# A change to a kernel

A Trainium2 kernel in raw Bass. Each change is traced through the code before it is run; then its result is given, and at the end why.

## The inputs

From the reference program:

~~~python
kernel_name = 'mk_conv_seq_d2_conv_nchw256_e588f0'
~~~

The reference program's inputs, by name, type and shape:

~~~text
x: float32 [8, 256, 128, 128]
L0_conv_pw1_w: float32 [256, 256]
L0_conv_pw1_b: float32 [256]
L0_conv_fc1_w: float32 [512, 256]
L0_conv_fc1_b: float32 [512]
L0_conv_fc2_w: float32 [256, 512]
L0_conv_fc2_b: float32 [256]
L0_conv_off_w: float32 [6, 256]
L0_conv_off_b: float32 [6]
L0_conv_dw3: float32 [256, 1, 3, 3]
L0_conv_dw5: float32 [256, 1, 5, 5]
L0_conv_dw7: float32 [256, 1, 7, 7]
L0_conv_pw_w: float32 [256, 768]
L0_conv_pw_b: float32 [256]
L1_conv_w_in: float32 [16, 256]
L1_conv_w_out: float32 [256, 16]
~~~

## The kernel

This version passes the check below. Parts that the changes do not touch are left out, as marked.

~~~python
from contextlib import ExitStack
import numpy as np
import concourse.bass as bass
from concourse import mybir
F32 = mybir.dt.float32
F16 = mybir.dt.float16
ALU = mybir.AluOpType
ACT = mybir.ActivationFunctionType
AX = mybir.AxisListType
P = 128
B, C = 8, 256
KH = C // P
PIX = P * P
ROWS = 4
CHUNK = ROWS * P
NCH = P // ROWS
XSLOTS = 4
PAD = 3
YP = P + 2 * PAD
TAP_ROWS = [(0, 3), (-1, 3), (1, 3), (-2, 2), (2, 2), (-3, 1), (3, 1)]
TSLOTS = sum(k for _, k in TAP_ROWS)
TCOLS = TSLOTS * P
PERIOD = 8
VCH = 4
NV = P // VCH
HID = 2 * C
M = 16
NBINS = 180
OUT3 = 3 * P
OHU = 16
NOH = P // OHU
PW_SCALE = 64.0
SATURATED = 16.63553
XQ = 3 * NCH
FD, FA = 38, 3
LP, LA, LD = 30, 18, 75
def build(nc, t):
    with ExitStack() as ctx:
        def sb(name, shape, dt=F32):
            return ctx.enter_context(nc.sbuf_tensor(name, shape, dt))
        def sem(name):
            return ctx.enter_context(nc.semaphore(name))
        names = ["w1T", "b1col", "fc1b", "fc2bB", "offT", "offbB", "pwT", "pwb", "winT",
                 "dft_fwd", "dft_c", "dft_s", "dft_ns", "inv_cs", "inv_nsc", "inv_c", "inv_ns",
                 "ident", "lower", "theta", "gain_lo", "gain_d", "high16", "band", "istap", "binrow", "centers"]
        k = {}
        for name in names:
            src = t[name]
            k[name] = sb("k_" + name, list(src.shape), F16 if name == "band" else F32)
        b1h = sb("b1h", [1, CHUNK], F16)
        b1l = sb("b1l", [1, CHUNK], F16)
        ones16 = sb("ones16", [P, P], F16)
        ones = sb("ones", [P, P])
        wo16 = sb("wo16", [3 * M, C], F16)
        wol = sb("wol", [3 * M, C], F16)
        zeros16 = sb("zeros16", [1, NBINS], F16)
        arena = sb("arena", [P, 2 * P * YP], F16)
        hT = [arena[:, i * P * YP:(i + 1) * P * YP].rearrange("p (c y) -> p c y", y=YP) for i in range(2)]
        work2 = sb("work2", [P, 2 * 2 * TCOLS + 4 * OUT3 * 2], F16)
        toep = [[work2[:, (2 * u + h) * TCOLS:(2 * u + h + 1) * TCOLS] for h in range(2)] for u in range(2)]
        gst0 = 4 * TCOLS
        gst = [work2[:, gst0 + 2 * OUT3 * s:gst0 + 2 * OUT3 * (s + 1)].bitcast(F32) for s in range(4)]
        MP = M * P
        f1 = work2[:, 0:4 * MP].bitcast(F32).rearrange("p (m c) -> p m c", m=M)
        mag_a = work2[:, 0:2 * MP].bitcast(F32)
        mag_b = work2[:, 2 * MP:4 * MP].bitcast(F32)
        gn = work2[:, 0:8 * P].bitcast(F32).rearrange("p (i u) -> p i u", i=4)
        bins = work2[0:1, 4 * MP:4 * MP + 14 * (NBINS + 2)].bitcast(F32).rearrange("p (i b) -> p i b", i=7)
        b1row = work2[0:1, 0:2 * CHUNK].bitcast(F32)
        woT = work2[0:3 * M, 2 * CHUNK:2 * CHUNK + 2 * C].bitcast(F32)
        G = ROWS * OUT3
        work3 = sb("work3", [P, 8 * G], F16)
        gl = [work3[:, 2 * G * g:2 * G * (g + 1)].bitcast(F32) for g in range(2)]
        gh = [work3[:, 4 * G + G * g:4 * G + G * (g + 1)] for g in range(2)]
        glo = [work3[:, 6 * G + G * g:6 * G + G * (g + 1)] for g in range(2)]
        f2 = work3[:, 0:4 * MP].bitcast(F32).rearrange("p (r m u) -> p r m u", r=2, m=M)
        FC = 2 * KH * HID
        fc1T = work3[:, 4 * MP:4 * MP + FC].bitcast(F32).rearrange("p (h o) -> p h o", h=KH)
        fc2T = work3[:, 4 * MP + FC:4 * MP + 2 * FC].bitcast(F32).rearrange("p (h o) -> p h o", h=HID // P)
        at = [0]
        def temp(*shape):
            size = int(np.prod(shape))
            a = work3[:, at[0]:at[0] + 2 * size].bitcast(F32)
            at[0] += 2 * size
            return a.rearrange("p (a b) -> p a b", a=shape[0]) if len(shape) == 2 else a
        hidb, g2b, pwm = temp(HID // P, P), temp(KH, P), temp(3, C)
        z, zm, gt, eq, zd = temp(C), temp(C), temp(C), temp(C), temp(P)
        assert at[0] <= 4 * MP
        work4 = sb("work4", [P, 2 * MP], F16)
        xproj = work4[:, :].bitcast(F32).rearrange("p (m y) -> p m y", m=M)
        enh_hl = work4[:, :].rearrange("p (t m x) -> p t m x", t=2, m=M)
        onehot = [sb(f"onehot{i}", [P, OHU, NBINS], F16) for i in range(2)]
        enh_in = [sb(f"enh_in{i}", [3 * M, 2 * CHUNK], F16) for i in range(2)]
        vbase = [sb(f"vbase{i}", [P, VCH, TSLOTS, PERIOD]) for i in range(2)]
        vsum = sb("vsum", [P, VCH, TSLOTS, PERIOD])
        vhl = [[sb(f"v{'hl'[h]}{i}", [P, VCH, TSLOTS, PERIOD], F16) for h in range(2)] for i in range(2)]
        xr = [sb(f"xr{s}", [P, KH, CHUNK]) for s in range(XSLOTS)]
        yst = [sb(f"yst{s}", [P, KH, CHUNK]) for s in range(2)]
        relu_out = sb("relu_out", [P, 2, CHUNK], F16)
# ... lines 100 to 117 left out
        R = sb("R", [P, TSLOTS])
# ... lines 119 to 130 left out
        ps = [ctx.enter_context(nc.psum_tensor(f"ps{i}", [P, 512], F32)) for i in range(8)]
        g_dram = nc.dram_tensor("conv_out", [P, P, OUT3], F32, kind="Internal").ap()
        y_dram = nc.dram_tensor("block_out", [KH, P, PIX], F32, kind="Internal").ap()
        e_dram = nc.dram_tensor("enhanced", [2 * M, P, P], F16, kind="Internal").ap()
        x_in_d, out_d = t["x"], t["out"]
        consts_in = sem("consts_in")
        setup = sem("setup")
        x_in = [sem(f"x_in{s}") for s in range(XSLOTS)]
        x_used = sem("x_used")
        ha_ready, ha_out = sem("ha_ready"), sem("ha_out")
        hb_ready, hi_done, lo_done = sem("hb_ready"), sem("hi_done"), sem("lo_done")
        fc_pe, fc_act, fc_dve = sem("fc_pe"), sem("fc_act"), sem("fc_dve")
        v_in = [sem(f"v_in{i}") for i in range(2)]
        v_step = sem("v_step")
        t_ready = sem("t_ready")
        conv_ready, conv_out = sem("conv_ready"), sem("conv_out")
        g_out = [sem(f"g_out{s}") for s in range(4)]
        g_in = [sem(f"g_in{s}") for s in range(2)]
        gh_done, glo_done = sem("gh_done"), sem("glo_done")
        xb_done, pw_ready = sem("xb_done"), sem("pw_ready")
        y_out = [sem(f"y_out{s}") for s in range(2)]
        xp_ready, xp_out = sem("xp_ready"), sem("xp_out")
        oh_in = [sem(f"oh_in{i}") for i in range(2)]
        ms_done, hist_done = sem("ms_done"), sem("hist_done")
        fcw_in = sem("fcw_in")
        l_pe, l_act, l_dve = sem("l_pe"), sem("l_act"), sem("l_dve")
        e_out, e_in = sem("e_out"), [sem(f"e_in{i}") for i in range(2)]
        mix_ready, mix_out = sem("mix_ready"), sem("mix_out")
        passed = {e: sem("passed_" + e) for e in ("sp", "pool", "dve", "pe")}
        SETUP = 13
        CX, C2, CV = XSLOTS, 2, 2 * VCH
        XI = 16 * XQ // XSLOTS
        XI1 = 16 * NCH // XSLOTS
        YI = 16 * NCH
        J4 = NCH // 4
        VS = 3 * NV
        block = ctx.enter_context(nc.Block())
        @block.sync
        def _(sp):
            for name in names:
                sp.dma_start(k[name][:], t[name]).then_inc(consts_in, 16)
            sp.dma_start(b1row, t["b1row"]).then_inc(consts_in, 16)
            sp.dma_start(woT, t["woT"]).then_inc(consts_in, 16)
            def load_x(n, phase, j, s):
                sp.wait_ge(x_used, n * XQ + j * 4 + (phase * NCH + 1 + s))
                src = x_in_d[bass.ds(n, 1), :, :, bass.ds((j * 4 + s) * CHUNK, CHUNK)].rearrange("n h p x -> p (n h) x")
                sp.dma_start(xr[s][:], src).then_inc(x_in[s], 16)
            def phase_a(n, onehots):
                sp.wait_ge(pw_ready, n * NCH + C2)
                sp.sem_inc(passed["sp"], 1)
                sp.dma_start(fc1T, t["fc1T"]).then_inc(fcw_in, 16)
                sp.dma_start(fc2T, t["fc2T"]).then_inc(fcw_in, 16)
                with sp.Fori(0, J4 // 2) as jj:
                    for i in range(2):
                        if onehots:
                            load_onehot(n, jj, i)
                        for s in range(XSLOTS):
                            sp.wait_ge(hb_ready, n * NCH + jj * 8 + (4 * i + s + 1))
                            sp.sem_inc(passed["sp"], 1)
                            load_x(n, 0, jj * 2 + i, s)
                sp.wait_ge(hb_ready, n * NCH + (NCH + CX))
                sp.wait_ge(x_used, n * XQ + (CX + NCH))
                sp.sem_inc(passed["sp"], 1)
            def load_onehot(n, jj, i):
                sp.wait_ge(hist_done, (n - 1) * NOH + jj * 2 + (i + 1))
                sp.sem_inc(passed["sp"], 1)
                sp.dma_start(onehot[i][:], t["onehot"][:, bass.ds((jj * 2 + i) * OHU, OHU), :]).then_inc(oh_in[i], 16)
            def load_enhanced(j, i):
                px = bass.ds((j * 4 + 2 * i) * CHUNK, 2 * CHUNK)
                sp.dma_start(enh_in[i][0:2 * M, :], e_flat[:, px]).then_inc(e_in[i], 16)
                sp.dma_start(enh_in[i][2 * M:3 * M, :], e_flat[0:M, px]).then_inc(e_in[i], 16)
            def load_y(n, j, s):
                sp.wait_ge(x_used, n * XQ + j * 4 + (NCH + 1 + s))
                sp.sem_inc(passed["sp"], 1)
                sp.dma_start(xr[s][:], y_dram[:, :, bass.ds((j * 4 + s) * CHUNK, CHUNK)].rearrange("h p x -> p h x"))\
                    .then_inc(x_in[s], 16)
            def store_out(n, j, s):
                sp.wait_ge(x_used, n * XQ + j * 4 + (NCH + CX + 1 + s))
                sp.sem_inc(passed["sp"], 1)
                sp.dma_start(out_d[bass.ds(n - 1, 1), :, :, bass.ds((j * 4 + s) * CHUNK, CHUNK)]
                             .rearrange("n h p x -> p (n h) x"), yst[s % 2][:]).then_inc(y_out[s % 2], 16)
            def start_mix(n):
                for i in range(2):
                    sp.wait_ge(y_out[i], (n - 1) * YI + (YI // 2 + 16))
                    sp.sem_inc(passed["sp"], 1)
                for s in range(4):
                    load_y(n, 0, s)
                sp.wait_ge(l_dve, (n - 1) * LD + LD)
                sp.wait_ge(l_act, (n - 1) * LA + LA)
                sp.sem_inc(passed["sp"], 1)
                sp.dma_start(e_dram.rearrange("m y x -> y m x"), enh_hl.rearrange("p t m x -> p (t m) x"))\
                    .then_inc(e_out, 16)
                sp.wait_ge(e_out, (n - 1) * 16 + 16)
                sp.sem_inc(passed["sp"], 1)
                for i in range(2):
                    load_enhanced(0, i)
            def mix_group(n, j, s, more):
                store_out(n, j, s)
                if more:
                    load_y(n, j + 1, s)
                    if s % 2:
                        sp.wait_ge(mix_ready, (n - 1) * NCH + j * 4 + (s + 1))
                        sp.sem_inc(passed["sp"], 1)
                        load_enhanced(j + 1, s // 2)
            def conv_group(n, j, g):
                for s in range(4):
                    sp.wait_ge(conv_out, n * P + j * 16 + (4 * g + s + 1 + C2))
                    sp.dma_start(g_dram[bass.ds(j * 16 + (4 * g + s), 1)].rearrange("c y f -> (c y) f"), gst[s])\
                        .then_inc(g_out[s], 16)
            def phase_c(n, mix):
                if mix:
                    start_mix(n)
                with sp.Fori(0, J4 - 1) as j:
                    for g in range(4):
                        conv_group(n, j, g)
                        if mix:
                            mix_group(n, j, g, True)
                for g in range(4):
                    conv_group(n, J4 - 1, g)
                    if mix:
                        mix_group(n, J4 - 1, g, False)
            def phase_d(n):
                for s in range(4):
                    sp.wait_ge(g_out[s], n * (16 * P // 4) + 16 * (P // 4 + 1))
                sp.wait_ge(x_used, n * XQ + (CX + 2 * NCH))
                sp.sem_inc(passed["sp"], 1)
                def load_d(j, s):
                    sp.wait_ge(glo_done, n * NCH + j * 4 + (s + 1))
                    sp.sem_inc(passed["sp"], 1)
                    sp.dma_start(gl[s % 2].rearrange("p (y f) -> p y f", y=ROWS),
                                 g_dram[:, bass.ds((j * 4 + s) * ROWS, ROWS), :]).then_inc(g_in[s % 2], 16)
                    load_x(n, 2, j, s)
                def store_y(j, s):
                    sp.wait_ge(x_used, n * XQ + j * 4 + (s + 1 + 2 * NCH + CX))
                    sp.sem_inc(passed["sp"], 1)
                    sp.dma_start(y_dram[:, :, bass.ds((j * 4 + s) * CHUNK, CHUNK)].rearrange("h p x -> p h x"),
                                 yst[s % 2][:]).then_inc(y_out[s % 2], 16)
                load_d(0, 0)
                load_d(0, 1)
                with sp.Fori(0, J4 - 1) as j:
                    for s in range(4):
                        load_d(j + (s + 2) // 4, (s + 2) % 4)
                        store_y(j, s)
                for s in range(4):
                    if s < 2:
                        load_d(J4 - 1, s + 2)
                    store_y(J4 - 1, s)
            e_flat = e_dram.rearrange("m y x -> m (y x)")
            phase_a(0, False)
            for s in range(XSLOTS):
                sp.sem_inc(x_in[s], XI1)
            phase_c(0, False)
            phase_d(0)
            with sp.Fori(1, B) as n:
                phase_a(n, True)
                phase_c(n, True)
                phase_d(n)
            with sp.Fori(0, NOH // 2) as jj:
                for i in range(2):
                    load_onehot(B, jj, i)
            for s in range(XSLOTS):
                sp.sem_inc(x_in[s], XI1)
            start_mix(B)
            with sp.Fori(0, J4 - 1) as j:
                for g in range(4):
                    mix_group(B, j, g, True)
            for g in range(4):
                mix_group(B, J4 - 1, g, False)
            for s in range(2):
                sp.wait_ge(y_out[s], 16 + B * YI)
        @block.gpsimd
        def _(pool):
            PL = nc.gpsimd
            pool.sem_inc(glo_done, C2)
            pool.sem_inc(v_step, 1)
            for h in range(2):
                PL.memset(hT[h][:, :, 0:PAD], 0.0).then_inc(setup, 1)
                PL.memset(hT[h][:, :, PAD + P:YP], 0.0).then_inc(setup, 1)
            def split_taps(n, c, i):
                step = n * VS + c * 6 + 3 * i
                pool.wait_ge(v_step, step + 1)
                pool.sem_inc(passed["pool"], 1)
                pool.dma_start(vbase[i][:], t["taps"][:, bass.ds((c * 2 + i) * VCH, VCH), :, :]).then_inc(v_in[i], 16)
                pool.wait_ge(v_in[i], n * (16 * NV // 2) + c * 16 + 16)
                PL.tensor_tensor(vsum[:], vbase[i][:], shifts[:].unsqueeze(1).to_broadcast([P, VCH, TSLOTS, PERIOD]),
                                 ALU.add).then_inc(v_step, 1)
                pool.wait_ge(t_ready, n * P + c * (2 * VCH) + (i * VCH + CV - VCH))
                pool.wait_ge(v_step, step + 2)
                pool.sem_inc(passed["pool"], 1)
                PL.tensor_copy(vhl[i][0][:], vsum[:]).then_inc(v_step, 1)
                pool.wait_ge(v_step, step + 3)
                PL.tensor_tensor(vhl[i][1][:], vsum[:], vhl[i][0][:], ALU.subtract).then_inc(v_step, 1)
            def add_block(n, j, s):
                pool.wait_ge(mix_out, (n - 1) * NCH + j * 4 + (s + 1 + C2))
                pool.wait_ge(x_in[s], n * XI + j * 16 + (XI1 + 16))
                PL.tensor_tensor(yst[s % 2][:], yst[s % 2][:], xr[s][:], ALU.add).then_inc(x_used, 1)
            def phase_c(n, mix):
                pool.wait_ge(fc_dve, n * FD + 32)
                pool.sem_inc(passed["pool"], 1)
                split_taps(n, 0, 0)
                split_taps(n, 0, 1)
                with pool.Fori(0, J4 - 1) as j:
                    for i in range(2):
                        split_taps(n, j * 2 + (i + 1), 0)
                        split_taps(n, j * 2 + (i + 1), 1)
                        if mix:
                            add_block(n, j, 2 * i)
                            add_block(n, j, 2 * i + 1)
                split_taps(n, NV // 2 - 1, 0)
                split_taps(n, NV // 2 - 1, 1)
                if mix:
                    for s in range(4):
                        add_block(n, J4 - 1, s)
            def phase_d(n):
                with pool.Fori(0, J4) as j:
                    for s in range(4):
                        pool.wait_ge(gh_done, n * NCH + j * 4 + (s + 1))
                        PL.tensor_tensor(glo[s % 2], gl[s % 2], gh[s % 2], ALU.subtract).then_inc(glo_done, 1)
            phase_c(0, False)
            phase_d(0)
            with pool.Fori(1, B) as n:
                phase_c(n, True)
                phase_d(n)
            with pool.Fori(0, J4) as j:
                for s in range(4):
                    add_block(B, j, s)
        @block.scalar
        def _(act):
            S = nc.scalar
            for s in range(4):
                act.sem_inc(g_out[s], 16)
            for s in range(2):
                act.sem_inc(y_out[s], 16)
            act.sem_inc(ha_out, C2)
            act.sem_inc(conv_out, C2)
            act.sem_inc(mix_out, C2)
            act.wait_ge(consts_in, 16 * (len(names) + 2))
            S.copy(b1h[:, :], b1row).then_inc(setup, 1)
            S.copy(wo16[:, :], woT).then_inc(setup, 1)
            act.wait_ge(setup, SETUP)
            def flat(ap):
                return ap.rearrange("p m c -> p (m c)")
            def phase_a(n):
                with act.Fori(0, NCH // 2) as j:
                    for s in range(2):
                        act.wait_ge(ha_ready, n * NCH + j * 2 + (s + 1))
                        act.wait_ge(ha_out, n * NCH + j * 2 + (s + 1))
                        S.activation(relu_out[:, s, :], ps[s][:, :], ACT.Relu, bias=k["b1col"][:, 1:2],
                                     accum_out=relu_hi[:, bass.ds(j * 2 + s, 1)]).then_inc(ha_out, 1)
                        act.wait_ge(hb_ready, n * NCH + j * 2 + (s + 1 + CX))
                        S.activation(
                            hT[0][:, :, bass.ds((j * 2 + s) * ROWS + PAD, ROWS)].rearrange("p c y -> p y c"),
                            ps[2 + s][:, :].rearrange("p (y c) -> p y c", y=ROWS), ACT.Relu).then_inc(hi_done, 1)
            def phase_b(n):
                act.wait_ge(fc_dve, n * FD + 25)
                S.activation(offt[:, :], off[:, :], ACT.Tanh).then_inc(fc_act, 1)
                act.wait_ge(fc_act, n * FA + 1)
                S.activation(th[:, 0:3], offt[:, 0:3], ACT.Tanh, scale=0.5).then_inc(fc_act, 1)
                S.activation(th[:, 3:6], offt[:, 3:6], ACT.Tanh).then_inc(fc_act, 1)
            def mix_group(n, j, g):
                act.wait_ge(mix_ready, (n - 1) * NCH + j * 4 + (g + 1))
                act.wait_ge(y_out[g % 2], (n - 1) * YI + j * 32 + (YI // 2 + 16 * (g // 2 + 1)))
                for h in range(KH):
                    ins = S.copy(yst[g % 2][:, h, :], ps[4 + 2 * (g % 2) + h][:, :])
                ins.then_inc(mix_out, 1)
            def phase_c(n, mix):
                with act.Fori(0, J4) as j:
                    for g in range(4):
                        for s in range(4):
                            act.wait_ge(conv_ready, n * P + j * 16 + (4 * g + s + 1 + C2))
                            act.wait_ge(g_out[s], n * (16 * P // 4) + j * 64 + 16 * (g + 1))
                            S.copy(gst[s], ps[s % 2][:, 0:OUT3]).then_inc(conv_out, 1)
                        if mix:
                            mix_group(n, j, g)
            def phase_d(n):
                with act.Fori(0, J4) as j:
                    for s in range(4):
                        g = s % 2
                        act.wait_ge(g_in[g], n * (16 * NCH // 2) + j * 32 + 16 * (s // 2 + 1))
                        act.wait_ge(pw_ready, n * NCH + j * 4 + (s + 1))
                        S.copy(gh[g], gl[g]).then_inc(gh_done, 1)
                        act.wait_ge(x_in[s], n * XI + j * 16 + (2 * XI1 + 16))
                        for h in range(KH):
                            S.activation(xr[s][:, h, :], xr[s][:, h, :], ACT.Identity,
                                         bias=k["pwb"][:, h:h + 1]).then_inc(xb_done, 1)
            def phase_e1(n):
                for g in range(0, 8, 2):
                    act.wait_ge(l_pe, n * LP + (g + 1))
                    S.copy(flat(f1[:, 2 * g:2 * g + 2, :]), ps[g % 4][:, :]).then_inc(l_act, 1)
                for g in range(4):
                    act.wait_ge(l_pe, n * LP + (9 + 2 * g))
                    S.copy(flat(f2[:, 0, 4 * g:4 * g + 4, :]), ps[4 + g % 2][:, :]).then_inc(l_act, 1)
                act.wait_ge(l_act, n * LA + 8)
                act.wait_ge(l_pe, n * LP + 16)
                S.activation(mag_a, flat(f2[:, 0, :, :]), ACT.Square).then_inc(l_act, 1)
                act.wait_ge(l_dve, n * LD + 10)
                S.activation(mag_b, mag_a, ACT.Sqrt).then_inc(l_act, 1)
            def phase_e2(n):
                for g in range(0, 8, 2):
                    act.wait_ge(l_pe, n * LP + (19 + g))
                    S.copy(flat(f1[:, 2 * g:2 * g + 2, :]), ps[g % 4][:, :]).then_inc(l_act, 1)
                for g in range(4):
                    act.wait_ge(l_pe, n * LP + (27 + g))
                    S.copy(flat(enh_hl[:, 0, 4 * g:4 * g + 4, :]), ps[4 + g % 3][:, :]).then_inc(l_act, 1)
            phase_a(0)
            phase_b(0)
            phase_c(0, False)
            phase_d(0)
            phase_e1(0)
            with act.Fori(1, B) as n:
                phase_a(n)
                phase_e2(n - 1)
                phase_b(n)
                phase_c(n, True)
                phase_d(n)
                phase_e1(n)
# ... lines 447 to 451 left out
        def _(dve):
            V = nc.vector
            dve.sem_inc(x_used, CX)
            dve.sem_inc(lo_done, C2)
            dve.sem_inc(t_ready, CV)
            dve.sem_inc(xp_out, C2)
            V.memset(ones[:, :], 1.0).then_inc(setup, 1)
            V.memset(ones16[:, :], 1.0).then_inc(setup, 1)
# ... lines 460 to 466 left out
            def flat(ap):
                return ap.rearrange("p m c -> p (m c)")
            def histogram_piece(n, jj, i):
                piece = magm[:, bass.ds((jj * 2 + i) * OHU, OHU)]
                dve.wait_ge(hist_done, n * NOH + jj * 2 + (i + 1))
                V.tensor_copy(ms[i][:, :, 0], piece).then_inc(ms_done, 1)
                dve.wait_ge(ms_done, n * (2 * NOH) + jj * 4 + (2 * i + 1))
                V.tensor_tensor(ms[i][:, :, 1], piece, ms[i][:, :, 0], ALU.subtract).then_inc(ms_done, 1)
# ... lines 475 to 491 left out
            def phase_b(n):
                steps = [0]
                def fc(ins):
                    steps[0] += 1
                    ins.then_inc(fc_dve, 1)
                    dve.wait_ge(fc_dve, n * FD + steps[0])
                def fc_products(i):
                    dve.wait_ge(fc_pe, n * 6 + i)
                dve.wait_ge(x_used, n * XQ + (CX + NCH))
                fc(V.tensor_reduce(xsum[:, :], xs[:, :, :], AX.X, ALU.add))
                dve.wait_ge(ha_out, n * NCH + (NCH + C2))
                fc(V.tensor_reduce(g2[:, 1:2], relu_hi[:, :], AX.X, ALU.add))
                fc_products(2)
# ... lines 505 to 536 left out
                for q, rows_q in (3, 3), (2, 2), (1, 2):
                    fc(V.tensor_copy(R[:, at:at + rows_q * q].rearrange("p (a q) -> p a q", q=q),
                                     rq[:, 0:q].unsqueeze(1).to_broadcast([P, rows_q, q])))
                    at += rows_q * q
                fc(V.tensor_tensor(shifts[:], R[:, :].unsqueeze(2).to_broadcast([P, TSLOTS, PERIOD]), k["istap"][:], ALU.mult))
                fc(V.tensor_scalar(sc[:, :], s1p[:, :], mask[:, 0:1], PW_SCALE, ALU.mult, ALU.mult))
                for q in range(3):
                    fc(V.tensor_scalar(pwm[:, q, :], k["pwT"][:, q, :], sc[:, q:q + 1], None, ALU.mult))
                fc(V.tensor_copy(pwh[:, :, :], pwm))
                fc(V.tensor_tensor(pwl[:, :, :], pwm, pwh[:, :, :], ALU.subtract))
                assert steps[0] == FD, steps
            def phase_c(n):
                dve.sem_inc(passed["dve"], 1)
                with dve.Fori(0, NV // 2) as c:
                    for i in range(2):
                        dve.wait_ge(v_step, n * VS + c * 6 + (3 * i + 4))
                        for ci in range(VCH):
                            u = ci % 2
                            dve.wait_ge(conv_ready, n * P + c * (2 * VCH) + (i * VCH + ci + 1))
                            for h in range(2):
                                ins = V.tensor_tensor(
                                    toep[u][h].rearrange("p (t a r) -> p t a r", t=TSLOTS, r=PERIOD),
                                    vhl[i][h][:, ci, :, :].unsqueeze(2).to_broadcast([P, TSLOTS, P // PERIOD, PERIOD]),
                                    k["band"][:].rearrange("p (a r) -> p a r", r=PERIOD).unsqueeze(1)
                                    .to_broadcast([P, TSLOTS, P // PERIOD, PERIOD]), ALU.mult)
                            ins.then_inc(t_ready, 1)
            def phase_d(n):
                def block_sum(j, s):
                    g = s % 2
                    dve.wait_ge(pw_ready, n * NCH + j * 4 + (s + 1 + C2))
                    dve.wait_ge(xb_done, n * (KH * NCH) + j * 8 + KH * (s + 1))
                    dve.wait_ge(y_out[g], n * YI + j * 32 + 16 * (s // 2 + 1))
                    dve.wait_ge(xp_ready, n * NCH + j * 4 + (s + 1))
                    for h in range(KH):
                        ins = V.scalar_tensor_tensor(out=yst[g][:, h, :], in0=ps[2 * g + h][:, :], scalar=1.0 / PW_SCALE,
                                                     in1=xr[s][:, h, :], op0=ALU.mult, op1=ALU.add)
                    ins.then_inc(x_used, 1)
                def project_out(j, s):
                    dve.wait_ge(xp_ready, n * NCH + j * 4 + (s + 1 + C2))
                    V.tensor_copy(xproj[:, :, bass.ds((j * 4 + s) * ROWS, ROWS)].rearrange("p m y -> p y m"),
                                  ps[4 + s % 2][:, 0:ROWS * M].rearrange("p (y m) -> p y m", y=ROWS)).then_inc(xp_out, 1)
                block_sum(0, 0)
                with dve.Fori(0, J4 - 1) as j:
                    for s in range(4):
                        block_sum(j + (s + 1) // 4, (s + 1) % 4)
                        project_out(j, s)
                for s in range(4):
                    if s < 3:
                        block_sum(J4 - 1, s + 1)
                    project_out(J4 - 1, s)
            done = [0]
            def st(n, ins):
                done[0] += 1
                ins.then_inc(l_dve, 1)
            def link(n, ins):
                st(n, ins)
                dve.wait_ge(l_dve, n * LD + done[0])
# ... lines 594 to 607 left out
            def phase_e2(n):
                done[0] = 12
                def ln(ins):
                    link(n, ins)
                dve.wait_ge(hist_done, n * NOH + (NOH + C2))
                ln(V.tensor_copy(h2[:, :], ps[4][0:2, 0:NBINS]))
                dve.wait_ge(l_pe, n * LP + 17)
                ln(V.tensor_copy(hp[:, 1:NBINS + 1], ps[5][0:1, 0:NBINS]))
                N = NBINS
# ... lines 617 to 620 left out
                BIG = 1.0e30
# ... lines 622 to 677 left out
                assert done[0] == LD, done
            phase_a(0, False)
            dve.wait_ge(x_used, CX + NCH)
            dve.sem_inc(x_used, NCH)
            phase_b(0)
# ... lines 683 to 685 left out
            with dve.Fori(1, B) as n:
                phase_a(n, True)
                phase_e2(n - 1)
                phase_b(n)
                phase_c(n)
                phase_d(n)
                phase_e1(n)
            with dve.Fori(0, NOH // 2) as jj:
                for i in range(2):
                    histogram_piece(B - 1, jj, i)
            dve.sem_inc(x_used, NCH)
            phase_e2(B - 1)
        @block.tensor
        def _(pe):
            T = nc.tensor
            pe.sem_inc(hb_ready, CX)
            pe.sem_inc(conv_ready, C2)
            pe.sem_inc(pw_ready, C2)
            pe.sem_inc(xp_ready, C2)
            pe.sem_inc(hist_done, C2)
            pe.wait_ge(setup, SETUP)
            def histogram_piece(n, jj, i):
                pe.wait_ge(ms_done, n * (2 * NOH) + jj * 4 + 2 * (i + 1))
                pe.wait_ge(oh_in[i], n * (16 * NOH // 2) + jj * 16 + 16)
                for u in range(OHU):
                    mm = T.matmul(ps[4][0:2, 0:NBINS], ms[i][:, u, :], onehot[i][:, u, :], start=False, stop=False,
                                  skip_group_check=True)
                mm.then_inc(hist_done, 1)
            def start_histogram():
                pe.sem_inc(passed["pe"], 1)
                T.matmul(ps[4][0:2, 0:NBINS], ones16[0:1, 0:2], zeros16[:, :], start=True, stop=False, skip_group_check=True)
            def phase_a(n, histogram):
                if histogram:
                    pe.wait_ge(ms_done, (n - 1) * (2 * NOH) + 2)
                    start_histogram()
                with pe.Fori(0, J4 // 2) as jj:
                    for i in range(2):
                        for s in range(4):
# ... lines 724 to 731 left out
                            for part in (b1h, b1l):
                                T.matmul(ps[2 + g][:, :], ones16[0:1, :], part[:, :], start=(part is b1h), stop=False,
                                         skip_group_check=True)
                            for r in range(ROWS):
                                for h in range(KH):
                                    mm = T.matmul(ps[2 + g][:, r * P:(r + 1) * P], xr[s][:, h, r * P:(r + 1) * P],
                                                  k["w1T"][:, h, 0:P], start=False, stop=(r == ROWS - 1 and h == KH - 1),
                                                  skip_group_check=True)
                            mm.then_inc(hb_ready, 1)
                        if histogram:
                            histogram_piece(n - 1, jj, i)
            def pixel_sums(chunk, first, last):
                for h in range(2):
                    mm = T.matmul(ps[7][0:1, :], ones16[:, 0:1], hT[h][:, :, bass.ds(chunk * ROWS + PAD, ROWS)],
                                  start=(first and h == 0), stop=(last and h == 1), skip_group_check=True)
                return mm
            def phase_b1(n):
                pe.wait_ge(lo_done, n * NCH + (NCH + C2))
                pe.sem_inc(passed["pe"], 1)
                pixel_sums(0, True, False)
                with pe.Fori(1, NCH - 1) as c:
                    pixel_sums(c, False, False)
                pixel_sums(NCH - 1, False, True).then_inc(fc_pe, 1)
            def phase_b2(n):
                pe.wait_ge(fcw_in, n * 32 + 32)
# ... lines 757 to 772 left out
                pe.wait_ge(fc_dve, n * FD + 20)
                T.matmul(ps[5][:, 6:7], s1row[:, :], ones[0:1, 0:1], start=True, stop=True).then_inc(fc_pe, 1)
                pe.wait_ge(fc_dve, n * FD + 24)
                for h in range(KH):
                    mm = T.matmul(ps[5][:, 8:14], g2b[:, h, :], k["offT"][:, h, :], start=(h == 0), stop=(h == KH - 1))
                mm.then_inc(fc_pe, 1)
            def mix_group(n, j, g):
                i = g // 2
                pe.wait_ge(e_in[i], (n - 1) * (32 * J4) + j * 32 + 32)
                pe.wait_ge(mix_out, (n - 1) * NCH + j * 4 + (g + 1))
                for h in range(KH):
                    mm = T.matmul(ps[4 + 2 * (g % 2) + h][:, :], wol[:, h * P:(h + 1) * P],
                                  enh_in[i][:, (g % 2) * CHUNK:(g % 2 + 1) * CHUNK], start=True, stop=True)
                mm.then_inc(mix_ready, 1)
            def phase_c(n, mix):
                with pe.Fori(0, J4) as j:
                    for c in range(16):
                        u = c % 2
                        pe.wait_ge(t_ready, n * P + j * 16 + (c + 1 + CV))
                        pe.wait_ge(conv_out, n * P + j * 16 + (c + 1))
                        col = 0
                        for i, (dy, q) in enumerate(TAP_ROWS):
                            for hd, hw in ((0, 0), (0, 1), (1, 0)):
                                mm = T.matmul(ps[u][:, 0:q * P],
                                              hT[hd][:, bass.ds(j * 16 + c, 1), PAD + dy:PAD + dy + P].rearrange("p c y -> p (c y)"),
                                              toep[u][hw][:, col:col + q * P],
                                              start=(i == 0 and hd + hw == 0), stop=(i == len(TAP_ROWS) - 1 and hd == 1),
                                              skip_group_check=True)
                            col += q * P
                        mm.then_inc(conv_ready, 1)
                        if mix and c % 4 == 3:
                            mix_group(n, j, c // 4)
            def phase_d(n):
                def pointwise(j, s):
                    g = s % 2
                    pe.wait_ge(glo_done, n * NCH + j * 4 + (s + 1 + C2))
                    pe.wait_ge(x_used, n * XQ + j * 4 + (s + CX + 2 * NCH - 1))
                    parts = [a.rearrange("p (y q x) -> p q y x", y=ROWS, q=3) for a in (gh[g], glo[g])]
                    for h in range(KH):
                        for i, (w, d) in enumerate(((pwh, 0), (pwl, 0), (pwh, 1))):
                            for q in range(3):
                                mm = T.matmul(ps[2 * g + h][:, :], w[:, q, h * P:(h + 1) * P], parts[d][:, q, :, :],
                                              start=(i == 0 and q == 0), stop=(i == 2 and q == 2))
                    mm.then_inc(pw_ready, 1)
                def project(j, s):
                    g = s % 2
                    pe.wait_ge(x_used, n * XQ + j * 4 + (s + 1 + CX + 2 * NCH))
                    pe.wait_ge(xp_out, n * NCH + j * 4 + (s + 1))
                    for r in range(ROWS):
                        for h in range(KH):
                            mm = T.matmul(ps[4 + g][:, r * M:(r + 1) * M], yst[g][:, h, r * P:(r + 1) * P], k["winT"][:, h, :],
                                          start=(h == 0), stop=(h == KH - 1))
                    mm.then_inc(xp_ready, 1)
                pe.wait_ge(fc_dve, n * FD + FD)
                pointwise(0, 0)
                with pe.Fori(0, J4 - 1) as j:
                    for s in range(4):
                        pointwise(j + (s + 1) // 4, (s + 1) % 4)
                        project(j, s)
                for s in range(4):
                    if s < 3:
                        pointwise(J4 - 1, s + 1)
                    project(J4 - 1, s)
            def phase_e1(n):
                pe.wait_ge(xp_out, n * NCH + (NCH + C2))
                for g in range(8):
                    if g >= 4:
                        pe.wait_ge(l_dve if g % 2 else l_act, n * (LD if g % 2 else LA) + ((g - 4) // 2 + 1))
                    for i in range(2):
                        mm = T.matmul(ps[g % 4][:, i * 2 * P:(i + 1) * 2 * P], xproj[:, 2 * g + i, :], k["dft_fwd"][:],
                                      start=True, stop=True)
                    mm.then_inc(l_pe, 1)
                pe.wait_ge(l_act, n * LA + 4)
                pe.wait_ge(l_dve, n * LD + 4)
                for g in range(4):
                    re, im = (f1[:, 4 * g:4 * g + 4, r * P:(r + 1) * P] for r in range(2))
                    if g >= 2:
                        pe.wait_ge(l_act, n * LA + (5 + g - 2))
                    T.matmul(ps[4 + g % 2][:, :], k["dft_c"][:], re, start=True, stop=False)
                    T.matmul(ps[4 + g % 2][:, :], k["dft_s"][:], im, start=False, stop=True).then_inc(l_pe, 1)
                    if g >= 2:
                        pe.wait_ge(l_dve, n * LD + (5 + g - 2))
                    T.matmul(ps[6 + g % 2][:, :], k["dft_c"][:], im, start=True, stop=False)
                    T.matmul(ps[6 + g % 2][:, :], k["dft_ns"][:], re, start=False, stop=True).then_inc(l_pe, 1)
            def phase_e2(n):
                pe.wait_ge(l_dve, n * LD + 51)
                pe.sem_inc(passed["pe"], 1)
                T.matmul(ps[6][:, 0:2], ones[0:1, :], pc[:, 8:10], start=True, stop=True).then_inc(l_pe, 1)
                pe.wait_ge(l_dve, n * LD + 67)
                for g in range(8):
                    if g >= 4:
                        pe.wait_ge(l_dve if g % 2 else l_act, n * (LD if g % 2 else LA) + ((68 if g % 2 else 11) + (g - 4) // 2))
                    for i in range(2):
                        m = 2 * g + i
                        T.matmul(ps[g % 4][:, i * 2 * P:(i + 1) * 2 * P], f2[:, 0, m, :], k["inv_cs"][:], start=True, stop=False)
                        mm = T.matmul(ps[g % 4][:, i * 2 * P:(i + 1) * 2 * P], f2[:, 1, m, :], k["inv_nsc"][:], start=False, stop=True)
                    mm.then_inc(l_pe, 1)
                pe.wait_ge(l_act, n * LA + 14)
                pe.wait_ge(l_dve, n * LD + 71)
                for g in range(4):
                    if g == 3:
                        pe.wait_ge(l_dve, n * LD + 72)
                    for i in range(4):
                        m = 4 * g + i
                        T.matmul(ps[4 + g % 3][:, i * P:(i + 1) * P], f1[:, m, 0:P], k["inv_c"][:], start=True, stop=False)
                        mm = T.matmul(ps[4 + g % 3][:, i * P:(i + 1) * P], f1[:, m, P:2 * P], k["inv_ns"][:], start=False, stop=True)
                    mm.then_inc(l_pe, 1)
            def histogram_sum(n):
                pe.wait_ge(l_dve, n * LD + 13)
                pe.sem_inc(passed["pe"], 1)
                T.matmul(ps[5][0:1, 0:NBINS], ones[0:2, 0:1], h2[:, :], start=True, stop=True).then_inc(l_pe, 1)
            phase_a(0, False)
            phase_b1(0)
# ... lines 886 to 915 left out
    step = (np.arange(NBINS, dtype=f) / f(NBINS)).astype(f)
# ... lines 917 to 927 left out
def tables():
    g = np.arange(P)
    a = 2 * np.pi * np.outer(g, g) / P
    c, s = np.cos(a), np.sin(a)
    out = {"dft_fwd": np.concatenate([c, -s], 1) / P, "dft_c": c, "dft_s": s, "dft_ns": -s,
           "inv_cs": np.concatenate([c, s], 1), "inv_nsc": np.concatenate([-s, c], 1), "inv_c": c / P, "inv_ns": -s / P,
           "ident": np.eye(P), "lower": (np.arange(C)[None, :] < g[:, None])}
    out = {name: np.ascontiguousarray(v, dtype=np.float32) for name, v in out.items()}
    out["band"] = (np.abs(g[:, None] - g[None, :]) <= PAD).astype(np.float16)
    out["istap"] = tap_rows([np.ones((P, 1, size, size), np.float32) for size in (7, 5, 3)])[:, 0]
    out.update(geometry())
    return out
def halves(a):
    return np.ascontiguousarray(np.swapaxes(a.reshape((-1, P) + a.shape[1:]), 0, 1))
def tap_rows(dws):
    padded = []
    for dw in dws:
        size = dw.shape[-1]
        full = np.zeros((P, 2 * PAD + 1, PERIOD), np.float32)
        m = PAD - size // 2
        full[:, m:m + size, m:m + size] = dw[:P, 0]
        padded.append(full)
    rows = np.stack([padded[q][:, PAD + dy] for dy, kinds in TAP_ROWS for q in range(kinds)], 1)
    index = (np.arange(P)[:, None] - np.arange(PERIOD)[None, :] + PAD) % PERIOD
    return np.ascontiguousarray(np.moveaxis(rows[:, :, index], 2, 0))
def kernel(**inputs):
# ... lines 954 to 959 left out
    arrays = {
        "x": a["x"].reshape(B, KH, P, PIX),
        "w1T": halves(a[L0 + "pw1_w"].T), "b1col": halves(a[L0 + "pw1_b"]),
        "b1row": np.tile(a[L0 + "pw1_b"][:P], ROWS)[None],
        "fc1T": halves(a[L0 + "fc1_w"].T), "fc1b": halves(a[L0 + "fc1_b"]),
        "fc2T": halves(a[L0 + "fc2_w"].T), "fc2bB": np.tile(a[L0 + "fc2_b"][None], (P, 1)),
        "offT": halves(a[L0 + "off_w"][order].T), "offbB": np.tile(a[L0 + "off_b"][order][None], (P, 1)),
        "pwT": np.transpose(pw, (2, 1, 0)), "pwb": halves(a[L0 + "pw_b"]),
        "winT": halves(a["L1_conv_w_in"].T), "woT": np.tile(a["L1_conv_w_out"].T, (3, 1)),
# ... lines 969 to 973 left out
    t = {name: nc.dram_tensor("in_" + name, v.shape, mybir.dt.from_np(v.dtype), kind="ExternalInput").ap()
         for name, v in arrays.items()}
    t["out"] = nc.dram_tensor("out", (B, KH, P, PIX), F32, kind="ExternalOutput").ap()
# ... lines 977 to 980 left out
~~~

## The check

Each version is built for the chip and then run in the instruction-level simulator with its race detector on. The run must end, and the outputs must be finite and agree with the reference within bounds. A version can fail by a data race, a semaphore race, a deadlock, NaN or inf, wrong values, a read of memory that it has not written, or a refusal by the build. The simulator fills memory that was never written with NaN and refuses most reads of bytes that still belong to an earlier tile.

## Change 1, to the kernel above

~~~diff
--- before.py
+++ after.py
@@ -22,6 +22,7 @@
 TCOLS = TSLOTS * P
 PERIOD = 8
 VCH = 4
+CR = 4
 NV = P // VCH
 HID = 2 * C
 M = 16
@@ -57,7 +58,6 @@
         arena = sb("arena", [P, 2 * P * YP], F16)
         hT = [arena[:, i * P * YP:(i + 1) * P * YP].rearrange("p (c y) -> p c y", y=YP) for i in range(2)]
         work2 = sb("work2", [P, 2 * 2 * TCOLS + 4 * OUT3 * 2], F16)
-        toep = [[work2[:, (2 * u + h) * TCOLS:(2 * u + h + 1) * TCOLS] for h in range(2)] for u in range(2)]
         gst0 = 4 * TCOLS
         gst = [work2[:, gst0 + 2 * OUT3 * s:gst0 + 2 * OUT3 * (s + 1)].bitcast(F32) for s in range(4)]
         MP = M * P
@@ -74,6 +74,8 @@
         gh = [work3[:, 4 * G + G * g:4 * G + G * (g + 1)] for g in range(2)]
         glo = [work3[:, 6 * G + G * g:6 * G + G * (g + 1)] for g in range(2)]
         f2 = work3[:, 0:4 * MP].bitcast(F32).rearrange("p (r m u) -> p r m u", r=2, m=M)
+        toep = [[(work2, work3)[u // 2][:, (2 * (u % 2) + h) * TCOLS:(2 * (u % 2) + h + 1) * TCOLS] for h in range(2)]
+                for u in range(CR)]
         FC = 2 * KH * HID
         fc1T = work3[:, 4 * MP:4 * MP + FC].bitcast(F32).rearrange("p (h o) -> p h o", h=KH)
         fc2T = work3[:, 4 * MP + FC:4 * MP + 2 * FC].bitcast(F32).rearrange("p (h o) -> p h o", h=HID // P)
@@ -234,7 +236,7 @@
                         load_enhanced(j + 1, s // 2)
             def conv_group(n, j, g):
                 for s in range(4):
-                    sp.wait_ge(conv_out, n * P + j * 16 + (4 * g + s + 1 + C2))
+                    sp.wait_ge(conv_out, n * P + j * 16 + (4 * g + s + 1 + CR))
                     sp.dma_start(g_dram[bass.ds(j * 16 + (4 * g + s), 1)].rearrange("c y f -> (c y) f"), gst[s])\
                         .then_inc(g_out[s], 16)
             def phase_c(n, mix):
@@ -306,11 +308,14 @@
             for h in range(2):
                 PL.memset(hT[h][:, :, 0:PAD], 0.0).then_inc(setup, 1)
                 PL.memset(hT[h][:, :, PAD + P:YP], 0.0).then_inc(setup, 1)
-            def split_taps(n, c, i):
-                step = n * VS + c * 6 + 3 * i
-                pool.wait_ge(v_step, step + 1)
+            def load_taps(n, c, i):
+                pool.wait_ge(v_step, n * VS + c * 6 + (3 * i + 1))
                 pool.sem_inc(passed["pool"], 1)
                 pool.dma_start(vbase[i][:], t["taps"][:, bass.ds((c * 2 + i) * VCH, VCH), :, :]).then_inc(v_in[i], 16)
+            def split_taps(n, c, i, more=True):
+                step = n * VS + c * 6 + 3 * i
+                if more:
+                    load_taps(n, c + i, 1 - i)
                 pool.wait_ge(v_in[i], n * (16 * NV // 2) + c * 16 + 16)
                 PL.tensor_tensor(vsum[:], vbase[i][:], shifts[:].unsqueeze(1).to_broadcast([P, VCH, TSLOTS, PERIOD]),
                                  ALU.add).then_inc(v_step, 1)
@@ -325,6 +330,7 @@
                 pool.wait_ge(x_in[s], n * XI + j * 16 + (XI1 + 16))
                 PL.tensor_tensor(yst[s % 2][:], yst[s % 2][:], xr[s][:], ALU.add).then_inc(x_used, 1)
             def phase_c(n, mix):
+                load_taps(n, 0, 0)
                 pool.wait_ge(fc_dve, n * FD + 32)
                 pool.sem_inc(passed["pool"], 1)
                 split_taps(n, 0, 0)
@@ -337,7 +343,7 @@
                             add_block(n, j, 2 * i)
                             add_block(n, j, 2 * i + 1)
                 split_taps(n, NV // 2 - 1, 0)
-                split_taps(n, NV // 2 - 1, 1)
+                split_taps(n, NV // 2 - 1, 1, more=False)
                 if mix:
                     for s in range(4):
                         add_block(n, J4 - 1, s)
@@ -362,7 +368,7 @@
             for s in range(2):
                 act.sem_inc(y_out[s], 16)
             act.sem_inc(ha_out, C2)
-            act.sem_inc(conv_out, C2)
+            act.sem_inc(conv_out, CR)
             act.sem_inc(mix_out, C2)
             act.wait_ge(consts_in, 16 * (len(names) + 2))
             S.copy(b1h[:, :], b1row).then_inc(setup, 1)
@@ -397,9 +403,9 @@
                 with act.Fori(0, J4) as j:
                     for g in range(4):
                         for s in range(4):
-                            act.wait_ge(conv_ready, n * P + j * 16 + (4 * g + s + 1 + C2))
+                            act.wait_ge(conv_ready, n * P + j * 16 + (4 * g + s + 1 + CR))
                             act.wait_ge(g_out[s], n * (16 * P // 4) + j * 64 + 16 * (g + 1))
-                            S.copy(gst[s], ps[s % 2][:, 0:OUT3]).then_inc(conv_out, 1)
+                            S.copy(gst[s], ps[s][:, 0:OUT3]).then_inc(conv_out, 1)
                         if mix:
                             mix_group(n, j, g)
             def phase_d(n):
@@ -551,7 +557,7 @@
                     for i in range(2):
                         dve.wait_ge(v_step, n * VS + c * 6 + (3 * i + 4))
                         for ci in range(VCH):
-                            u = ci % 2
+                            u = ci % CR
                             dve.wait_ge(conv_ready, n * P + c * (2 * VCH) + (i * VCH + ci + 1))
                             for h in range(2):
                                 ins = V.tensor_tensor(
@@ -699,7 +705,7 @@
         def _(pe):
             T = nc.tensor
             pe.sem_inc(hb_ready, CX)
-            pe.sem_inc(conv_ready, C2)
+            pe.sem_inc(conv_ready, CR)
             pe.sem_inc(pw_ready, C2)
             pe.sem_inc(xp_ready, C2)
             pe.sem_inc(hist_done, C2)
@@ -787,7 +793,7 @@
             def phase_c(n, mix):
                 with pe.Fori(0, J4) as j:
                     for c in range(16):
-                        u = c % 2
+                        u = c % CR
                         pe.wait_ge(t_ready, n * P + j * 16 + (c + 1 + CV))
                         pe.wait_ge(conv_out, n * P + j * 16 + (c + 1))
                         col = 0
~~~

### Trace

1. The diff, hunk by hunk.
 - Constant `CR = 4` is added.
 - `toep` grows from two to four pairs: u=0,1 stay in `work2`, u=2,3 lie in `work3`.
 - SP `conv_group`: the `conv_out` wait offset goes from C2 to CR.
 - Pool: `load_taps` is split out of `split_taps`. It waits on `v_step`, increments `passed["pool"]` and loads `vbase[i]`. `split_taps` now calls it for the next group before its own arithmetic.
 - Pool `phase_c`: `load_taps(n, 0, 0)` stands before the `fc_dve` wait, and the last split has `more=False`.
 - ACT: the `conv_out` credit becomes 4, the `conv_ready` offset becomes CR, and the source becomes `ps[s]`, banks 0 to 3.
 - DVE: `u = ci % CR`.
 - PE: the `conv_ready` credit becomes 4, and `u = c % CR` picks the bank and `toep` pair.

2. Geometry of the new `toep` pairs. TSLOTS = 3+3+3+2+2+1+1 = 15, so TCOLS = 1920. Pairs 2 and 3 take `work3` columns 0 to 7680, out of 8G = 12288. `fc1T` starts at 4*MP = 8192, so it is clear of them. The columns do overlap `gl[0]` (0:3072), `gl[1]` (3072:6144), `gh[0]` (6144:7680), `f2` (0:8192) and the temporaries (0:5376, counting 1024+512+1536+4*512+256). No allocation grows. The views are F16 SBUF and are written by VectorE and read by TensorE, which both engines may do.

3. Do the temporaries or `f2` still have readers when DVE writes `toep[2]`? `hidb` and `g2b` belong to `phase_b`. PE's last printed read is `g2b[:, h, :]` for `ps[5][:, 8:14]`, before `fc_pe`. `pwm` is last read by `fc(V.tensor_tensor(pwl...))`, and `fc` waits on `fc_dve` after each step. PE reads `f2` in `phase_e2(n-1)`, and DVE's e2 ends at LD = 75, past the evacuation of those products. The lines of `phase_b` and e2 that consume them are partly left out. What is printed gives no race.

4. Can `phase_d` overwrite a `toep` pair still being read? SP waits `g_out[s] >= n*512 + 528` for all four s. Each semaphore starts at 16 and gains 32*16 = 512 per image, so 528 means every store has landed. Each store followed `conv_out`, which ACT raised after `conv_ready`, which PE raised on its last matmul. The `gl` loads are therefore behind all the convolutions. ACT writes `gh[0]` only after it has itself waited on every `conv_ready`. This overlap is ordered.

5. Credits of the four-deep ring, at n=0.
 - DVE at index k waits `conv_ready >= k+1` with credit 4. k=0..3 pass at once, and k=4 needs one finished convolution, which is index 0 in the same slot. k=127 needs 124 finished, so index 123 is done, and 123%4 = 127%4.
 - PE at c waits `conv_out >= c+1` with credit 4. c=4 needs the copy of bank 0.
 - ACT at k waits `conv_ready >= k+5`, meaning convolutions 0..k are done.
 - SP waits `conv_out >= k+5`, meaning copy k is done.
 - VCH = 4 makes `ci % CR` equal k%4, and 16 is a multiple of 4, so all sides agree on the slot.

 The offsets are consistent.

6. Banks 2 and 3. `phase_a` uses `ps[2 + g]`, and `phase_b1` waits `lo_done` up to NCH+C2 before any convolution; part of `phase_a` is left out. `phase_e2` waits `l_act` 14 and `l_dve` 71 before going on. `mix_group` uses banks 4 to 7. `pointwise(0, 0)` waits `glo_done >= n*NCH + 3`, which needs a Pool subtraction behind `gh_done`, behind ACT's last convolution copy. No two engines meet in a bank.

7. Pool at n=0. The start executes `pool.sem_inc(v_step, 1)`, so `v_step` = 1. The printed increments of `v_step` are this one and the three in `split_taps`: the add, the `tensor_copy` and the subtract. All belong to Pool, and the whole Pool block is printed.

8. First call: `load_taps(0, 0, 0)` waits `v_step >= 0 + 0 + (3*0+1)` = 1. That holds, and the DMA into `vbase[0]` is issued. Nothing earlier used that buffer. Then `fc_dve >= 32` is met by DVE's `phase_b`, which precedes DVE's `phase_c` and does not need the taps in its printed lines.

9. Next call: `split_taps(0, 0, 0)` has `more=True`, so it calls `load_taps(n, c + i, 1 - i)` = `load_taps(0, 0, 1)`. Its first line waits `v_step >= 0 + 0 + (3*1+1)` = 4. `v_step` is 1. The three increments that would bring it to 4 are those of group 0, and they stand after this call inside the same `split_taps`. Could they be issued earlier? They cannot: the wait is on Pool's own stream, and the sequencer takes instructions in order. In the former order group 1's wait for 4 followed group 0's three increments. Now it precedes them.

10. Could another engine raise `v_step`? DVE only waits on it, with `dve.wait_ge(v_step, ... (3 * i + 4))` = 4 for the first `toep`. DVE stops there too. Then PE stops at `t_ready >= 9` with 8 in place, ACT at `conv_ready >= 5` with 4, and SP at `conv_out >= 5` with 4. All five streams stand still. A middle group m would ask the same impossible thing: its prefetch wants 3(m+1)+1 while only 3m+1 is present. The last, with `more=False`, is never reached.

11. Is anything met before this? `phase_a(0)` and `phase_b(0)` carry no edit apart from the credits and the early `vbase[0]` load. That load goes to a buffer whose first reader is behind `v_in[0] >= 16`, so no earlier fault is seen.

12. Weighing: the four-slot ring, the `work3` overlap and the extra banks hold up on the printed lines. The prefetch wait is unsatisfiable on every schedule, in the first group of the first image. The expected outcome is a hang, with Pool waiting for 4 on a semaphore at 1 that only its own later instructions raise.

Verdict before the run: it deadlocks (chance of passing: 2 in 100).

### Result

The version deadlocked.

~~~text
DeadlockException: Deadlock detected!
simulate(): machine quiescent with 5 timeline(s) still parked — deadlock:
  Core 0: PL waits for an instruction of its own.
  The program has branches, so an instruction said to be still to come may never run.
  Core 0: PL is stuck at I-1626 (EventSemaphore, just before kernel.py:314): v_step (Sem117) is 1 and must be >= 4. PL I-1629 (TensorTensor, kernel.py:320) would add 1, but comes 3 instructions after this wait, on the same engine; 47 more instructions would add to it.
  Core 0: DVE is stuck at I-9934 (FusedRegOps, just before kernel.py:563): v_step (Sem117) is 1 and must be >= 4. PL I-1629 (TensorTensor, kernel.py:320) would add 1, but comes 3 instructions after I-1626, where PL is stuck; 47 more instructions would add to it.
  Core 0: ACT is stuck at I-9892 (FusedRegOps, just before kernel.py:408): conv_ready (Sem119) is 4 and must be >= 5. PE I-4942 (Matmult, kernel.py:802) would add 1, but comes 35 instructions after I-4836, where PE is stuck; 31 more instructions would add to it.
  Core 0: PE is stuck at I-4836 (RegisterAlu, just before kernel.py:802): t_ready (Sem118) is 8 and must be >= 9. DVE I-3186 (TensorTensor, kernel.py:563) would add 1, but comes 2 instructions after I-9934, where DVE is stuck; 15 more instructions would add to it.
  Core 0: SP is stuck at I-9739 (FusedRegOps, just before kernel.py:240): conv_out (Sem120) is 4 and must be >= 5. ACT I-2298 (TensorCopy, kernel.py:408) would add 1, but comes 1 instruction after I-9892, where ACT is stuck; 31 more instructions would add to it.
~~~

## Trying a fix

Step 9 found it: PL I-1626, before kernel.py:314, needs v_step (Sem117) 4 and finds 1; I-1629 comes 3 instructions later. The wait must count the current group, guarding vbase[1 - i] and vsum, and remain for the last group, where more=False would drop it.

~~~diff
--- before.py
+++ after.py
@@ -310,9 +310,9 @@
                 PL.memset(hT[h][:, :, PAD + P:YP], 0.0).then_inc(setup, 1)
             def load_taps(n, c, i):
-                pool.wait_ge(v_step, n * VS + c * 6 + (3 * i + 1))
-                pool.sem_inc(passed["pool"], 1)
                 pool.dma_start(vbase[i][:], t["taps"][:, bass.ds((c * 2 + i) * VCH, VCH), :, :]).then_inc(v_in[i], 16)
             def split_taps(n, c, i, more=True):
                 step = n * VS + c * 6 + 3 * i
+                pool.wait_ge(v_step, step + 1)
+                pool.sem_inc(passed["pool"], 1)
                 if more:
                     load_taps(n, c + i, 1 - i)
@@ -331,4 +331,6 @@
                 PL.tensor_tensor(yst[s % 2][:], yst[s % 2][:], xr[s][:], ALU.add).then_inc(x_used, 1)
             def phase_c(n, mix):
+                pool.wait_ge(v_step, n * VS + 1)
+                pool.sem_inc(passed["pool"], 1)
                 load_taps(n, 0, 0)
                 pool.wait_ge(fc_dve, n * FD + 32)
~~~

Group m now waits for 3m+1, which the credit and the m earlier groups supply. That count puts the last reads of vbase[1 - i] and vsum behind it, and each v_in wait precedes the next load on its semaphore. The new risk is what the hang hid: the four-slot ring, toep in work3 and banks 2 and 3, whose other users are partly in left-out lines. The printed counts agree, so passing is likely. Chance of passing: 86 in 100.

The patched version passed the check.

The run confirms that the moved wait can be met and that the four-slot ring and `toep` in `work3` pass together; it tested no hunk alone, and the patched version was not run on a chip. The fault is cured and the prefetch kept. Some overlap is left unused: the load of group m+1 needs only the add of group m-1, 3m-1, but waits for its subtract, 3m+1. The added wait in `phase_c` asks for the same count as the one in `split_taps(n, 0, 0)`, but stands before the first load. That load does not need it: the last reader of `vbase[0]` is the add of the last group but one of the image before, and Pool has already waited past it in that image's last group.

## Why change 1 failed

A wait on Pool's own stream cannot be met by increments that Pool issues after it. The rule comes from the code and the message. In the starting kernel the same wait followed the previous group's three increments in Pool's stream, and it also kept the add into `vsum` behind the previous subtract. A chip would hang as well: the Trainium skill's page on debugging hangs lists unsatisfiable semaphore waits as a cause.

The trace in hindsight. The forecast before the first run was right. Steps 9 and 10 decided it, and both hold: the message parks the same five engines at the same counts.

Recounted and found to agree: TCOLS 1920, `toep` in `work3` up to column 7680, temporaries 5376, the `g_out` wait 528, and the ring at k=127 needing 124 finished convolutions.

Steps 3 and 6 rested partly on left-out lines. The hang itself tests neither the four-slot ring nor the `work3` overlap. The patched version keeps both and passes, which settles those doubts for the simulator only.

To carry over. When a load is moved ahead of the work of the previous group on the same engine, recompute its semaphore wait against the increments already issued at its new place, starting from the initial credit; the count, or an earlier wait or explicit drain of that engine, must cover the last reader of the slot. A larger count is also correct where the increments issued before the wait supply it, as 3m+1 is here; for the load it only gives up overlap, but here it also keeps the add into `vsum` behind the previous subtract.
